# A change to a kernel

A Trainium2 kernel in raw Bass for eight cores. Each change is traced through the code before it is run; then its result is given, and at the end why.

## The inputs

From the reference program:

~~~python
kernel_name = 'mk_decoder_preln_d1_seqx_r8_e34ec3'
~~~

The reference program's inputs, by name, type and shape, before any split over the cores:

~~~text
x: float32 [16, 128, 256]
ctx_512: float32 [16, 128, 64]
L0_attn_W_qkv: float32 [256, 3072]
L0_attn_W_out: float32 [2048, 256]
L0_attn_s: float32 [1, 8, 4]
L0_xattn_Wq: float32 [2048, 256]
L0_xattn_w_kc_q: float32 [16, 128, 192]
L0_xattn_w_kc_kv: float32 [16, 128, 64]
L0_xattn_W_qr: float32 [16, 192, 64]
L0_xattn_W_kr: float32 [16, 64, 64]
L0_xattn_Wo: float32 [256, 2048]
L0_ffn_router_w: float32 [8, 256]
L0_ffn_norm_w: float32 [256]
L0_ffn_gate_w: float32 [8, 256, 128]
L0_ffn_up_w: float32 [8, 256, 128]
L0_ffn_down_w: float32 [8, 128, 256]
~~~

## The kernel

This version passes the check below. Parts that the changes do not touch are left out, as marked.

~~~python
import numpy as np
import concourse.bass as bass
from concourse import mybir
from contextlib import ExitStack
F32 = mybir.dt.float32
F32R = mybir.dt.float32r
I32 = mybir.dt.int32
ALU = mybir.AluOpType
ACT = mybir.ActivationFunctionType
AX = mybir.AxisListType
NCORES = 8
BATCHES = 16
NB = BATCHES // NCORES
P = 128
D = 256
DC = D // P
HD = 64
LN_EPS = 1e-5
RMS_EPS = 1e-6
MASKED = -3.0e38
SU, CU = 4, 2
SELF = NB * SU
UNITS = SELF + NB * CU
NSTAGE = 6
ROOT_MAGIC = 0x5f3759df
ALSO_TIMES = [HD ** -0.5, -1.0, 0.5]
RSTEPS = 8
WARM = (0, 0)
PROJ = ["k", "q0", "q1", "q2", "q3", "v"]
ROPED = ["k", "q0", "q1", "q2", "q3"]
NPROJ, NROPE = len(PROJ), len(ROPED)
ROPE_BUF = {"k": 0, "q0": 1, "q1": 2, "q2": 0, "q3": 2}
ROPE_BEFORE = {"k": 3 - NROPE, "q0": 1 - NROPE, "q1": 4 - NROPE, "q2": 0, "q3": 2}
SPLIT_OUT, SPLIT_FFN, NSPLIT = 6, 10, 16
POOL_HI = (4, 5)
EXPERT_ORDER = [4, 5, 0, 1, 2, 3]
EXPERT_STEP = {5: [0, 1], 7: [2, 3], 8: [4, 5]}
def self_inputs(n):
    b, u = divmod(n, SU)
    own = lambda *what: [(b, w) for w in what]
    next_ = lambda *what: [(b + 1, w) for w in what if b + 1 < NB]
    if n >= SELF:
        return [], [], []
    return [(own("q2", "q3") if b == 0 else own("q2"), own("q2"), own("q1")),
            (own("v") if b == 0 else own("q3", "v"), own("q3"), own("q2")),
            (next_("k", "q0"), next_("k", "q0"), own("q3")),
            (next_("q1"), next_("q1"), next_("k", "q0"))][u]
TURNS = [("ln", 0), ("k", 0), ("q0", 0)]
BANKS = [("proj", 0, s) for s in range(3)]
MID = {3: [("b", 0)], 5: [("at", 1)], 6: [("a", 1)]}
EARLY = {2: [("g", 1)], 5: [("a", 0)], 6: [("at", 3)]}
LATE = {1: [("g", 0)], 3: [("b", 1)], 4: [("at", 0)], 5: [("at", 2)], 6: [("a", 2)]}
for _n in range(7):
    _made, _, _turned = self_inputs(_n)
    _qk = [(_w, _b) for _b, _w in _turned] + ([("ln", 1)] if _n == 1 else [])
    _weights = [("p0", _n - 2), ("p1", _n - 2)] if _n >= 2 else []
    TURNS += _weights + _qk if _n == 3 else _qk + _weights
    TURNS += {5: [("kv", 0)]}.get(_n, [])
    _banks = [("proj", _b, PROJ.index(_w)) for _b, _w in _made]
    BANKS += (MID[3] + _banks if _n == 3 else _banks[:1] + MID.get(_n, []) + EARLY.get(_n, []) + _banks[1:])
    BANKS += LATE.get(_n, [])
TURNS += [("p0", 5), ("p1", 5), ("ln", 2), ("p0", 6), ("p1", 6), ("kv", 1), ("p0", 7), ("p1", 7), ("p0", 8), ("p1", 8),
          ("ln", 3), ("p0", 9), ("p1", 9), ("p0", 10), ("p1", 10), ("p0", 11), ("p1", 11),
          ("h", 0), ("h", 1), ("h", 2), ("h", 3)]
BANKS += [("a", 3), ("cq", 0), ("cq", 1), ("n", 0), ("n", 1), ("n", 2), ("n", 3), ("cq", 3),
          ("gate", 0), ("up", 0), ("gate", 2), ("up", 2)]
def decoder_layer(nc, x, ctx, wqkv, wout, sink, wqr_t, wkr_t, wkcq_t, wq, wkckv, wo_t, router, norm_w,
                  experts, ident, mask, rope, rope_c, tri, out):
    with ExitStack() as stack:
        def sb(name, shape, dt=F32):
            return stack.enter_context(nc.sbuf_tensor(name, shape, dt))
        def sem(name):
            return stack.enter_context(nc.semaphore(name))
        def bank(name):
            return stack.enter_context(nc.psum_tensor(name, [P, 512], F32))
        def over(name, shape, dt, host, skip):
            return nc.alloc_sbuf_tensor_at(name, shape, dt, offset=nc.lookup_mloc(host).addr + skip)
        stage = [sb(f"stage{i}", [P, 1024]) for i in range(NSTAGE)]
        big_w = [sb(f"big_w_{x}", [P, 6144], F32R) for x in ("hi", "lo")]
        wqkv_sb = [w[:].rearrange("p (s c n) -> p s c n", s=NPROJ, c=DC) for w in big_w]
        gate_sb = [w[:, 0:2048].rearrange("p (c n) -> p c n", c=DC) for w in big_w]
        up_sb = [w[:, 2048:4096].rearrange("p (c n) -> p c n", c=DC) for w in big_w]
        down_sb = [w[:, 4096:6144].rearrange("p (e n) -> p e n", e=8) for w in big_w]
        wout_sb = [sb(f"wout_{x}", [P, 16, D], F32R) for x in ("hi", "lo")]
# ... lines 85 to 92 left out
        fold_a = over("fold_a", [P, DC, 8, P], F32, "wqr_sb", 0)
# ... lines 94 to 105 left out
        X = sb("X", [P, NB, D])
# ... lines 107 to 174 left out
        a_done, a_out = sem("fold_a_done"), sem("fold_a_out")
# ... lines 176 to 185 left out
        def flat(t):
            return t[:].rearrange("p a b -> p (a b)")
        def landing(k):
            return stage[k % NSTAGE][:], (ld_stage[k % NSTAGE], 16 * (k // NSTAGE + 1))
        def split_place(k):
            if SPLIT_OUT <= k < SPLIT_FFN:
                return [flat(w)[:, (k - SPLIT_OUT) * 1024:(k - SPLIT_OUT + 1) * 1024] for w in wout_sb]
            k = k if k < SPLIT_OUT else EXPERT_ORDER[k - SPLIT_FFN]
            return [w[:, k * 1024:(k + 1) * 1024] for w in big_w]
        def split_hi(k):
            if k in POOL_HI:
                return w_hi_pool, POOL_HI.index(k) + 1
            return w_hi, k + 1 - sum(p < k for p in POOL_HI)
        def split_lo(k):
            if k < SPLIT_OUT:
                return qkv_lo, k + 1
            return (wout_lo, k - SPLIT_OUT + 1) if k < SPLIT_FFN else (expert_lo, k - SPLIT_FFN + 1)
        def turn_bank(*item):
            return turn_ps[TURNS.index(item) % 2]
        def proj_bank(*item):
            return proj_ps[BANKS.index(item) % 2]
        def wait_turn_bank(pe, *item):
# ... lines 208 to 215 left out
            elif kind[0] == "q":
                pe.wait_ge(q_ready, SU * which + int(kind[1]) + 1)
            elif kind == "p0":
                pe.wait_ge(p_t0_ready, which + 1)
# ... lines 220 to 225 left out
        def wait_proj_bank(pe, *item):
# ... lines 227 to 230 left out
            if kind == "proj" and PROJ[which] == "v":
                pe.wait_ge(v_out, BANKS[i][1] + 1)
            elif kind == "proj":
                pe.wait_ge(rot_done, NROPE * BANKS[i][1] + which + 1)
            else:
                free = {"g": g_out, "b": b_out, "at": at_out, "a": a_out, "n": n_out, "cq": cq_ready,
                        "gate": silu_ready, "up": up_read}[kind]
                pe.wait_ge(free, which + 1)
        def hidden_there(i):
            return (hidden_first, i + 1) if i < 2 else (hidden_ready, i - 1)
        def gate_bank(i):
            return proj_bank("gate", i) if i % 2 == 0 else score_ps[0]
        def up_bank(i):
            return proj_bank("up", i) if i % 2 == 0 else score_ps[1]
        def latent_query_bank(i):
            return score_ps[0] if i == CU else proj_bank("cq", i)
        def proj_scale(b, what):
            return ln_also[0][:, b:b + 1] if what[0] == "q" else ln_rs[0][:, b, 0:1]
        def norm_bank(k):
            return turn_bank("ln", k)[:, 0:D] if k < 2 * NB else y_ps[:, D:2 * D]
        def queries_of(n):
            return q_t[n % 2]
        def last_of_batch(n):
            return n in (SU - 1, SELF - 1, SELF + CU - 1, UNITS - 1)
        def first_of_batch(n):
            return n == 0 or last_of_batch(n - 1)
        def scaled_here(part, b):
            return part == 1 and b == 0
        def halves_of(n):
            return 2 if n >= UNITS - CU else 1
        def parts_done(n, half):
            return n + 1 if halves_of(n) == 1 else UNITS - CU + 2 * (n - UNITS + CU) + half + 1
        def heads_in(n, half):
            return slice(0, 8) if halves_of(n) == 1 else slice(4 * half, 4 * half + 4)
        def batch_of(n):
            return n // SU if n < SELF else (n - SELF) // CU
        def nothing():
            pass
        block = stack.enter_context(nc.Block())
        @block.sync
        def _(sp):
            def load_chunk(k, src):
                if k >= NSTAGE:
                    sp.wait_ge(*split_lo(k - NSTAGE))
                    if k - NSTAGE < NPROJ:
                        sp.wait_ge(projected, k - NSTAGE + 1)
                place, (loaded, _) = landing(k)
                sp.dma_start(place, src).then_inc(loaded, 16)
            def load_expert(i):
                load_chunk(SPLIT_FFN + i, experts[:, EXPERT_ORDER[i]])
# ... lines 281 to 299 left out
            for k in (1, 2):
                load_chunk(SPLIT_OUT + k, wout[:, k])
            sp.wait_ge(projected, NPROJ + PROJ.index("q0") + 1)
            sp.dma_start(wq_sb[:, 0:8], wq[:, 0:8]).then_inc(ld_wq[0], 16)
            load_chunk(SPLIT_OUT + 3, wout[:, 3])
            sp.wait_ge(g_done, 2)
            sp.dma_start(wo_sb[:], wo_t).then_inc(ld_wo, 16)
            load_expert(0)
            sp.wait_ge(projected, NPROJ + PROJ.index("q2") + 1)
            sp.dma_start(wq_sb[:, 8:16], wq[:, 8:16]).then_inc(ld_wq[1], 16)
            load_expert(1)
# ... lines 311 to 319 left out
        def _(pe):
            def turn(dst, src):
                return nc.tensor.transpose(dst, src, ident_sb[:])
            def accumulate(ps, pairs, start, stop, left_lo, between=nothing, right_lo=None):
# ... lines 324 to 335 left out
                return last
            def turn_norm(k):
                pe.wait_ge(xn_ready, k + 1)
                if k < 2 * NB:
                    wait_turn_bank(pe, "ln", k)
                else:
                    pe.wait_ge(x_added, k - NB + 1)
                ps = norm_bank(k)
                for c in range(DC):
                    last = turn(ps[:, c * P:(c + 1) * P], xn[k % 2][:, c * P:(c + 1) * P])
                last.then_inc(ln_turned, 1)
            def project(b, what):
                seq = PROJ.index(what)
                wait_proj_bank(pe, "proj", b, seq)
                if b == 0:
                    pe.wait_ge(xn_t_ready, 1)
                    place, loaded = landing(seq)
                    if seq == 0:
                        pe.wait_ge(ld_first, 16)
                    else:
                        pe.wait_ge(*loaded)
                    chunk = place.rearrange("p (c n) -> p c n", c=DC)
                    for c in range(DC):
                        if seq == 0 and c == 1:
                            pe.wait_ge(*loaded)
                        last = nc.tensor.matmul(proj_bank("proj", b, seq)[:], xn_whole[:, c, :], chunk[:, c, :],
                                                start=c == 0, stop=c == DC - 1)
                    last.then_inc(projected, 1)
                    return
                if seq == 0:
                    pe.wait_ge(xn_t_hi, b)
                pe.wait_ge(*split_hi(seq))
                accumulate(proj_bank("proj", b, seq)[:],
                           [([t[:, c, :] for t in xn_t[b]], [w[:, seq, c, :] for w in wqkv_sb]) for c in range(DC)],
                           True, True, (xn_t_ready, b + 1), right_lo=split_lo(seq)).then_inc(projected, 1)
            def turn_qk(b, what):
                pe.wait_ge(roped_done, b * NROPE + ROPED.index(what) + 1)
                wait_turn_bank(pe, what, b)
                ps = turn_bank(what, b)
                src = roped[ROPE_BUF[what]][:].rearrange("p a b c -> p (a b c)")
                for m in range(4):
                    last = turn(ps[:, m * P:(m + 1) * P], src[:, m * P:(m + 1) * P])
                last.then_inc(qk_turned, 1)
            def scores(n):
                b, u = batch_of(n), n % SU if n < SELF else 0
                if n < SELF:
                    pe.wait_ge(q_ready, n + 1)
                    if u == 0:
                        pe.wait_ge(k_ready, b + 1)
                else:
                    pe.wait_ge(cq_ready, n - SELF + 1)
                    pe.wait_ge(kv_ready, b + 1)
                if n:
                    pe.wait_ge(peaked, 2 * n)
                for m in range(4):
                    for j in range(2):
                        rows_j = slice(j * HD, (j + 1) * HD)
                        last = nc.tensor.matmul(score_ps[j][:, m * P:(m + 1) * P], queries_of(n)[rows_j, m, :],
                                                k_t[b][rows_j, u, :], start=True, stop=True)
                        if m == 3:
                            last.then_inc(scored, 1)
            def turn_weights(n, pieces=(), between=nothing):
                if halves_of(n) == 2:
                    for j in range(2):
                        if j == 1:
                            between()
                        wait_turn_bank(pe, f"p{j}", n)
                        pe.wait_ge(normed, parts_done(n, j))
                        if n == UNITS - 1 and j == 1:
                            pe.wait_ge(last_normed, 1)
                        for m in range(4):
                            last = turn(turn_bank(f"p{j}", n)[:, m * P:(m + 1) * P], probs[n % 4][:, 4 * j + m, :])
                        last.then_inc(p_turned, 1)
                    return
                pe.wait_ge(normed, n + 1)
                for j in range(2):
                    wait_turn_bank(pe, f"p{j}", n)
                    ps = turn_bank(f"p{j}", n)
                    for m in range(4):
                        last = turn(ps[:, m * P:(m + 1) * P], probs[n % 4][:, 4 * j + m, :])
                    last.then_inc(p_turned, 1)
                    if j == 0:
                        for piece, i in pieces:
                            fill[piece](i)
            def weigh_values(n):
                pe.wait_ge(p_t0_ready, n + 1)
                pe.wait_ge(p_t1_ready, n + 1)
                if n:
                    pe.wait_ge(o_ready, n)
                for j in range(2):
                    values = (v_n[n // SU][:, 2 * (n % SU) + j, :] if n < SELF else latents[:, batch_of(n), 0, :])
                    last = nc.tensor.matmul(pv_ps[j * HD:(j + 1) * HD, :], values, probs_t[j][:],
                                            start=True, stop=True)
                last.then_inc(pv_done, 1)
            def project_out(n):
                w = n % SU if n < SELF else (n - SELF) % CU
                weights = wout_sb if n < SELF else fold_n
                if n < SU:
                    pe.wait_ge(wout_lo, n + 1)
                if n >= SELF:
                    pe.wait_ge(n_out, 4)
                pe.wait_ge(o_hi, n + 1)
                if first_of_batch(n) and n:
                    pe.wait_ge(x_added, n // SU if n < SELF else NB + (n - SELF) // CU)
                if n == UNITS - CU:
                    pe.wait_ge(logit_read, 1)
                accumulate(y_ps[:, 0:D],
                           [([o[:, m, :] for o in head_out[n % 2]], [t[:, 4 * w + m, :] for t in weights])
                            for m in range(4)],
                           first_of_batch(n), last_of_batch(n), (o_ready, n + 1)).then_inc(o_used, 1)
            def head(i, j):
                return 8 * (i // 4) + 4 * j + i % 4
# ... lines 448 to 459 left out
            def fold_keys(v):
                wait_proj_bank(pe, "b", v)
                pe.wait_ge(g_out, v + 1)
                pe.wait_ge(ld_wkr, 16)
                for m in range(4):
                    last = nc.tensor.matmul(proj_bank("b", v)[:, m * P:(m + 1) * P], fold_g[v][:, m * P:(m + 1) * P],
                                            wkr_sb[:, 4 * v + m, :], start=True, stop=True)
                last.then_inc(b_done, 1)
            def fold_inputs(t):
                wait_proj_bank(pe, "at", t)
                pe.wait_ge(b_out, t // 2 + 1)
                pe.wait_ge(ld_wq[t // 2], 16)
                for i in range(2):
                    for j in range(2):
                        cols = slice(((2 * t + i) % 4) * P + j * HD, ((2 * t + i) % 4) * P + (j + 1) * HD)
                        last = nc.tensor.matmul(proj_bank("at", t)[j * HD:(j + 1) * HD, i * D:(i + 1) * D],
                                                fold_b[t // 2][:, cols], wq_sb[:, head(2 * t + i, j), :],
                                                start=True, stop=True)
                last.then_inc(at_done, 1)
            def turn_inputs(t):
                wait_proj_bank(pe, "a", t)
                pe.wait_ge(at_out, t + 1)
                for c in range(DC):
                    for i in range(2):
                        last = turn(proj_bank("a", t)[:, (2 * c + i) * P:(2 * c + i + 1) * P],
                                    fold_at[t % 2][:, i * D + c * P:i * D + (c + 1) * P])
                last.then_inc(a_done, 1)
            def fold_outputs(t):
                wait_proj_bank(pe, "n", t)
                pe.wait_ge(ld_wkckv, 16)
                pe.wait_ge(ld_wo, 16)
                for i in range(2):
                    for j in range(2):
                        h = head(2 * t + i, j)
                        last = nc.tensor.matmul(proj_bank("n", t)[j * HD:(j + 1) * HD, i * D:(i + 1) * D],
                                                wkckv_sb[:, h, :], wo_sb[:, h, :], start=True, stop=True)
                last.then_inc(n_done, 1)
            def latent_queries(i):
                b, u = divmod(i, CU)
                if u == 0:
                    pe.wait_ge(xn_t_ready, NB + b + 1)
                pe.wait_ge(a_out, 4)
                if i == CU:
                    pe.wait_ge(peaked, 2 * (SELF + CU) - 1)
                else:
                    wait_proj_bank(pe, "cq", i)
                for m in range(4):
                    for c in range(DC):
                        last = nc.tensor.matmul(latent_query_bank(i)[:, m * P:(m + 1) * P],
                                                fold_a[:, c, 4 * u + m, :], xn_tf[b][:, c, :],
                                                start=(c == 0), stop=(c == DC - 1))
                last.then_inc(cq_done, 1)
            def turn_latents(b):
                pe.wait_ge(kv_copied, 1)
                wait_turn_bank(pe, "kv", b)
                turn(turn_bank("kv", b)[:, 0:P], latents[:, b].rearrange("p a d -> p (a d)")).then_inc(kv_turned, 1)
            fill = {"g": fold_queries, "b": fold_keys, "at": fold_inputs, "a": turn_inputs, "n": fold_outputs,
                    "cq": latent_queries}
            def logits(b):
                pe.wait_ge(xn_t_ready, 2 * NB + b + 1)
                pe.wait_ge(rw_ready, 4)
                accumulate(y_ps[:, 0:8],
                           [([t[:, c, :] for t in xn_t[b]], [w[:, c, :] for w in router_w]) for c in range(DC)],
                           True, True, (xn_t_ready, 2 * NB + b + 1)).then_inc(logit_done, 1)
            def experts_gate(b, half):
                i, cols = 2 * b + half, slice(half * 512, (half + 1) * 512)
                if i == 0:
                    pe.wait_ge(expert_lo, 4)
                if half == 0:
                    pe.wait_ge(xn_t_hi, NB + b)
                    wait_proj_bank(pe, "gate", i)
                elif b == 0:
                    pe.wait_ge(peaked, 2 * UNITS)
                else:
                    pe.wait_ge(silu_ready, i - 1)
                accumulate(gate_bank(i)[:],
                           [([t[:, c, :] for t in xn_t[b]], [w[:, c, cols] for w in gate_sb]) for c in range(DC)],
                           True, True, (xn_t_ready, 2 * NB + b + 1)).then_inc(gate_done, 1)
            def experts_up(b, half, between=nothing):
                i, cols = 2 * b + half, slice(half * 512, (half + 1) * 512)
                if i == 0:
                    pe.wait_ge(expert_lo, 6)
                if half == 0:
                    wait_proj_bank(pe, "up", i)
                elif b == 0:
                    pe.wait_ge(peaked, 2 * UNITS)
                else:
                    pe.wait_ge(up_read, i - 1)
                accumulate(up_bank(i)[:],
                           [([t[:, c, :] for t in xn_t[b]], [w[:, c, cols] for w in up_sb]) for c in range(DC)],
                           True, True, (xn_t_ready, 2 * NB + b + 1), between).then_inc(up_done, 1)
            def turn_hidden(b, half):
                i = 2 * b + half
                pe.wait_ge(*hidden_there(i))
                wait_turn_bank(pe, "h", i)
                for e in range(4):
                    last = turn(turn_bank("h", i)[:, e * P:(e + 1) * P], hidden[i][:, e * P:(e + 1) * P])
                last.then_inc(h_turned, 1)
# ... lines 558 to 568 left out
            def keep_busy(count):
                for _ in range(count):
                    nc.tensor.matmul(y_ps[:, 0:P], no_mask[:], no_mask[:], start=True, stop=True)
# ... lines 572 to 586 left out
            turn_qk(0, "q2")
            turn_norm(1)
            project(0, "v")
            fold_queries(0)
            scores(2)
            turn_qk(0, "q3")
            project(1, "k")
            turn_weights(0)
            fold_queries(1)
            project(1, "q0")
            scores(3)
            weigh_values(0)
            turn_weights(1, [("b", 0)])
            turn_qk(1, "k")
            turn_qk(1, "q0")
            project(1, "q1")
            fold_keys(1)
            project_out(0)
            scores(4)
            turn_qk(1, "q1")
            weigh_values(1)
            project(1, "q2")
            turn_weights(2)
            fold_inputs(0)
            project_out(1)
            scores(5)
            turn_qk(1, "q2")
            weigh_values(2)
            project(1, "q3")
            turn_weights(3, [("at", 1)])
            turn_inputs(0)
            project(1, "v")
            fold_inputs(2)
            project_out(2)
            turn_latents(0)
            scores(6)
            turn_qk(1, "q3")
            weigh_values(3)
            turn_weights(4, [("a", 1)])
            fold_inputs(3)
            project_out(3)
            turn_inputs(2)
            scores(7)
            weigh_values(4)
            turn_weights(5, [("a", 3)])
            turn_norm(2)
            latent_queries(0)
            project_out(4)
            weigh_values(5)
            turn_weights(6)
            scores(8)
            project_out(5)
            latent_queries(1)
            turn_latents(1)
            weigh_values(6)
            turn_weights(7)
            scores(9)
            project_out(6)
            fold_outputs(0)
            weigh_values(7)
            fold_outputs(1)
            project_out(7)
            fold_outputs(2)
            turn_weights(8)
            fold_outputs(3)
            turn_norm(3)
            weigh_values(8)
            latent_queries(2)
            turn_weights(9)
            scores(10)
            weigh_values(9)
            project_out(8)
            project_out(9)
            latent_queries(3)
            turn_norm(4)
            turn_weights(10, between=lambda: scores(11))
            logits(0)
            experts_gate(0, 0)
            weigh_values(10)
            experts_up(0, 0)
            experts_gate(0, 1)
            turn_weights(11)
            project_out(10)
            weigh_values(11)
            experts_up(0, 1, lambda: project_out(11))
            turn_hidden(0, 0)
# ... lines 673 to 685 left out
        def _(dve):
            steps = [0]
            def then(ins):
                steps[0] += 1
                mine = steps[0]
                ins.then_inc(norm_step, 1)
                yield
                dve.wait_ge(norm_step, mine)
# ... lines 694 to 706 left out
            def statistics(k, b):
                nc.vector.bn_stats(ln_st[:, k, :], X[:, b, :]).then_inc(stats, 1)
            def center_tokens(k, b, scale=None):
                if k >= 2:
                    dve.wait_ge(ln_turned, k - 1)
                if k == NB:
                    dve.wait_ge(at_done, 2)
                nc.vector.tensor_scalar(xn[k % 2], X[:, b, :], ln_mv[:, k, 0:1], scale, ALU.subtract,
                                        *(() if scale is None else (ALU.mult,))).then_inc(xn_ready, 1)
            def also(part, seqs):
                nc.vector.tensor_scalar(ln_also[part][:, seqs], ln_rs[part][:, seqs, 0], ALSO_TIMES[part], None,
                                        ALU.mult).then_inc(scale_ready, 1)
# ... lines 719 to 730 left out
            def residual_and_norm(i):
                b, part = i % NB, 1 + i // NB
                k = NB + i
                dve.wait_ge(o_used, (SU * (i + 1)) if i < NB else SELF + CU * (i - NB + 1))
                nc.vector.tensor_tensor(X[:, b, :], y_ps[:, 0:D], X[:, b, :], ALU.add).then_inc(x_added, 1)
                yield
                dve.wait_ge(x_added, i + 1)
                statistics(k, b)
                yield
                dve.wait_ge(stats, k + 1)
                yield from then(nc.vector.bn_aggr(ln_mv[:, k, :], ln_st[:, k, :]))
                if not scaled_here(part, b):
                    center_tokens(k, b)
                own, rms = root[0][:, 0:1], root[0][:, 1:2]
                yield from then(nc.vector.tensor_scalar(own, ln_mv[:, k, 1:2], LN_EPS, None, ALU.add))
                if part == 2:
                    yield from then(nc.vector.reciprocal(rms, own))
                    nc.vector.tensor_scalar(ln_square[:, b:b + 1], rms, 2.0, None, ALU.mult)
                    yield from then(nc.vector.tensor_scalar(rms, rms, ln_mv[:, k, 1:2], RMS_EPS, ALU.mult, ALU.add))
                yield from inverse_root(ln_rs[part][:, b, 0:part], part)
                if scaled_here(part, b):
                    center_tokens(k, b, ln_rs[part][:, b, 0:1])
                if part == 2:
                    nc.vector.tensor_tensor(ln_both[:, b:b + 1], ln_rs[2][:, b, 0:1], ln_rs[2][:, b, 1:2], ALU.mult)
                also(part, slice(b, b + 1))
            def weave(chain, *others):
                for other in others:
                    next(chain, None)
                    other()
                for _ in chain:
                    pass
            def steps_of(chain, count):
                return [lambda: next(chain, None)] * count
            def low_half(dst, whole, hi):
                return nc.vector.tensor_tensor(dst, whole, hi.bitcast(F32), ALU.subtract)
            def split(k):
                dve.wait_ge(*split_hi(k))
                hi, lo = split_place(k)
                low_half(lo, landing(k)[0], hi).then_inc(split_lo(k)[0], 1)
            def take_tokens(k, hi_too=False):
                hi, lo = xn_t[k % 2]
                if hi_too:
                    dve.wait_ge(ln_turned, k + 1)
                    nc.vector.tensor_copy(flat(hi), norm_bank(k)).then_inc(xn_t_hi, 1)
                dve.wait_ge(xn_t_hi, k if k < NB else k - NB)
                low_half(flat(lo), norm_bank(k), flat(hi)).then_inc(xn_t_ready, 1)
# ... lines 777 to 788 left out
            def add_rotated(b, what):
                i = b * NROPE + ROPED.index(what)
                dve.wait_ge(rot_done, i + 1)
                dst = roped[ROPE_BUF[what]][:].rearrange("p h (t a) d -> p h t a d", a=2)[:, :, :, 0, :]
                for t in range(2):
                    last = nc.vector.tensor_tensor(dst[:, :, t, :], rot[i % 2][:, 0, :, t, :],
                                                   rot[i % 2][:, 1, :, 1 - t, :], ALU.add)
                last.then_inc(roped_done, 1)
            def peaks(n, others=(), middle=()):
                buf, u, masked = n % 4, n % SU, n < SELF
                if n >= 4:
                    dve.wait_ge(p_turned, 2 * (n - 3))
                b = batch_of(n)
                if masked:
                    dve.wait_ge(sink_ready, SU)
                elif not scaled_here(1, b):
                    dve.wait_ge(scale_ready, b + 2)
                for half in range(2):
                    dve.wait_ge(scored, 2 * n + half + 1)
                    nc.vector.memset(gate_keeper[:, 2 * buf + half:2 * buf + half + 1], 0.0)
                    for i in range(4):
                        h = 4 * half + i
                        last = nc.vector.tensor_tensor_reduce(
                            out=rows[buf][:, h, 1:P + 1], in0=score_ps[half][:, i * P:(i + 1) * P],
                            in1=(mask_sb if masked else no_mask)[:],
                            scale=-1.0 if masked or scaled_here(1, b) else ln_also[1][:, b:b + 1],
                            scalar=rows[buf][:, h, P + 1:P + 2] if masked else -MASKED,
                            op0=ALU.add, op1=ALU.min, accum_out=neg_peak[:, buf, h:h + 1])
                        if i == 3:
                            last.then_inc(peaked, 1)
                        if h < len(others):
                            others[h]()
                    for piece in middle if half == 0 else ():
                        piece()
            def inverse_sums(n, half=0):
                buf, heads = n % 4, heads_in(n, half)
                dve.wait_ge(exped, parts_done(n, half))
                nc.vector.reciprocal(inv_sum[:, buf, heads], row_sum[:, buf, heads])\
                    .then_inc(inv_ready, 1)
            def normalise_last():
                n = UNITS - 1
                dve.wait_ge(inv_ready, parts_done(n, 1))
                nc.vector.tensor_tensor(probs[n % 4][:, 6:8, :], probs[n % 4][:, 6:8, :],
                                        inv_sum[:, n % 4, 6:8][:, :, None].to_broadcast([P, 2, P]), ALU.mult)\
                    .then_inc(last_normed, 1)
            def take_weights(n, both=False):
                if n:
                    dve.wait_ge(pv_done, n)
                for j in range(2 if both else 1):
                    dve.wait_ge(p_turned, 2 * n + j + 1)
                    nc.vector.tensor_copy(probs_t[j][:], turn_bank(f"p{j}", n)[:])\
                        .then_inc((p_t0_ready, p_t1_ready)[j], 1)
            def take_heads(n):
                dve.wait_ge(o_hi, n + 1)
                hi, lo = head_out[n % 2]
                low_half(flat(lo), pv_ps[:], flat(hi)).then_inc(o_ready, 1)
            def fold_b_out(v):
                dve.wait_ge(b_done, v + 1)
                if v == 0:
                    dve.wait_ge(ln_turned, NB)
                else:
                    dve.wait_ge(qk_turned, NROPE + ROPED.index("q0") + 1)
                nc.vector.tensor_copy(fold_b[v][:], proj_bank("b", v)[:]).then_inc(b_out, 1)
            def fold_a_out(t):
                dve.wait_ge(a_done, t + 1)
                nc.vector.tensor_copy(fold_a[:, :, 2 * t:2 * t + 2, :],
                                      proj_bank("a", t)[:].rearrange("p (c i k) -> p c i k", c=DC, i=2))\
                    .then_inc(a_out, 1)
            def fold_n_out(t):
                dve.wait_ge(n_hi, t + 1)
                hi, lo = [flat(w)[:, t * 512:(t + 1) * 512] for w in fold_n]
                low_half(lo, proj_bank("n", t)[:], hi).then_inc(n_out, 1)
            def router_weights():
                dve.wait_ge(ld_ffn, 16 * 3)
# ... lines 863 to 871 left out
                def step(ins):
                    k[0] += 1
                    mine = b * RSTEPS + k[0]
                    ins.then_inc(r_step, 1)
                    yield
                    dve.wait_ge(r_step, mine)
# ... lines 878 to 901 left out
            def gate_silu(b, half):
                i = 2 * b + half
                dve.wait_ge(gate_tanh, i + 1)
                nc.vector.scalar_tensor_tensor(out=gate_s[i], in0=gate_t[i], scalar=1.0,
                                               in1=gate_bank(i)[:], op0=ALU.add, op1=ALU.mult)\
                    .then_inc(silu_ready, 1)
# ... lines 908 to 917 left out
            def weigh_gates():
                dve.wait_ge(silu_ready, 2 * NB)
                by_expert = gate_s[3].rearrange("p (e t) -> p e t", e=4)
                nc.vector.tensor_tensor(by_expert, by_expert, r_cw[1][:, 4:8][:, :, None].to_broadcast([P, 4, P]),
                                        ALU.mult).then_inc(gates_weighed, 1)
            def take_hidden(b, half):
                dve.wait_ge(h_t_hi, 2 * b + half + 1)
                hi, lo = hidden_t[half]
                low_half(flat(lo), turn_bank("h", 2 * b + half)[:], flat(hi)).then_inc(h_t_ready, 1)
            def expert_residual(b):
                dve.wait_ge(down_done, 2 * b + 2)
                nc.vector.tensor_tensor(X[:, b, :], (pv_ps, y_ps)[b][:, 0:D], X[:, b, :], ALU.add)\
                    .then_inc(y_added, 1)
# ... lines 931 to 964 left out
            fold_b_out(1)
            peaks(4)
            take_heads(1)
            inverse_sums(3)
            take_weights(2)
            rotate(1, "q2")
            peaks(5)
            take_heads(2)
            inverse_sums(4)
            take_weights(3)
            rotate(1, "q3")
            fold_a_out(0)
            peaks(6)
            take_heads(3)
            inverse_sums(5)
            take_weights(4)
            fold_a_out(1)
            weave(residual_and_norm(0))
            fold_a_out(3)
            inverse_sums(6)
            peaks(7, middle=[lambda: take_heads(4)])
            take_heads(5)
            inverse_sums(7)
            peaks(8)
            take_heads(6)
            take_weights(7)
            inverse_sums(8)
            peaks(9)
            fold_n_out(0)
            take_heads(7)
            fold_n_out(1)
            weave(residual_and_norm(1), nothing, nothing, nothing, lambda: inverse_sums(9), nothing, nothing,
                  lambda: fold_n_out(2), nothing, lambda: fold_n_out(3), nothing)
            take_heads(8)
            take_weights(9)
            peaks(10)
            take_heads(9)
            inverse_sums(10)
            norm_2, router_0 = residual_and_norm(2), router(0)
            for _ in range(4):
# ... lines 1005 to 1030 left out
        def _(act):
            def split(k):
                place, loaded = landing(k)
                if k == 0:
                    act.wait_ge(ld_first, 16)
                act.wait_ge(*loaded)
                if k >= SPLIT_FFN:
                    act.wait_ge(projected, NB * NPROJ)
                nc.scalar.activation(split_place(k)[0], place, ACT.Copy).then_inc(w_hi, 1)
            def take_tokens(k):
                act.wait_ge(ln_turned, k + 1)
                if k == 0 or NB <= k < 2 * NB:
                    nc.scalar.activation(flat(xn_tf[k % 2] if k else xn_whole), norm_bank(k), ACT.Copy)\
                        .then_inc(xn_t_ready, 1)
                else:
                    nc.scalar.activation(flat(xn_t[k % 2][0]), norm_bank(k), ACT.Copy)\
                        .then_inc(xn_t_hi, 1)
            def take_plain(b, what):
                seq = PROJ.index(what)
                act.wait_ge(projected, b * NPROJ + seq + 1)
                act.wait_ge(scale_ready, 1)
                ps = proj_bank("proj", b, seq)
                scale = proj_scale(b, what)
                if what == "v":
                    nc.scalar.activation(v_n[b][:].rearrange("p a b -> p (a b)"), ps[:], ACT.Copy, scale=scale)\
                        .then_inc(v_out, 1)
                    return
                if b * NROPE + ROPE_BEFORE[what] >= 0:
                    act.wait_ge(qk_turned, b * NROPE + ROPE_BEFORE[what] + 1)
                dst = roped[ROPE_BUF[what]][:].rearrange("p h (t a) d -> p h t a d", a=2)[:, :, :, 1, :]
                src = ps[:].rearrange("p (h t a d) -> p h t a d", t=2, a=2, d=16)[:, :, :, 1, :]
                nc.scalar.activation(dst, src, ACT.Copy, scale=scale).then_inc(plain_out, 1)
            def take_qk(b, what):
                act.wait_ge(qk_turned, b * NROPE + ROPED.index(what) + 1)
                ps = turn_bank(what, b)
                if what == "k":
                    nc.scalar.activation(flat(k_t[b]), ps[:], ACT.Copy).then_inc(k_ready, 1)
                else:
                    n = b * SU + int(what[1])
                    if n >= 2:
                        act.wait_ge(scored, 2 * n - 2)
                    nc.scalar.activation(flat(q_t[n % 2]), ps[:], ACT.Copy).then_inc(q_ready, 1)
            def take_latents(b):
                act.wait_ge(kv_turned, b + 1)
                act.wait_ge(scored, 2 * SU * (b + 1))
                nc.scalar.activation(k_t[b][:, 0, :], turn_bank("kv", b)[:, 0:P], ACT.Copy).then_inc(kv_ready, 1)
            def take_latent_queries(i):
                act.wait_ge(cq_done, i + 1)
                act.wait_ge(scored, 2 * (SELF + i) - 2)
                nc.scalar.activation(flat(queries_of(SELF + i)), latent_query_bank(i)[:], ACT.Copy)\
                    .then_inc(cq_ready, 1)
            def exponentials(n, between, early=nothing):
                buf = n % 4
                count = P + 1 if n < SELF else P
                act.wait_ge(peaked, 2 * n + 1)
                for h in range(8):
                    if h == 2:
                        early()
                    if h == 4:
                        between()
                        act.wait_ge(peaked, 2 * n + 2)
                    last = nc.scalar.activation(rows[buf][:, h, 0:count], rows[buf][:, h, 1:1 + count], ACT.Exp,
                                                bias=neg_peak[:, buf, h:h + 1], scale=-1.0,
                                                accum_out=row_sum[:, buf, h:h + 1])
                    if h == 7 or (h == 3 and halves_of(n) == 2):
                        last.then_inc(exped, 1)
            def take_weights(n, both=False):
                if n:
                    act.wait_ge(pv_done, n)
                if both:
                    act.wait_ge(p_turned, 2 * n + 1)
                    nc.scalar.activation(probs_t[0][:], turn_bank("p0", n)[:], ACT.Copy).then_inc(p_t0_ready, 1)
                act.wait_ge(p_turned, 2 * n + 2)
                nc.scalar.activation(probs_t[1][:], turn_bank("p1", n)[:], ACT.Copy).then_inc(p_t1_ready, 1)
            def take_heads(n):
                act.wait_ge(pv_done, n + 1)
                if n >= 2:
                    act.wait_ge(o_used, n - 1)
                nc.scalar.activation(flat(head_out[n % 2][0]), pv_ps[:], ACT.Copy).then_inc(o_hi, 1)
            def fold_g_out(v):
                act.wait_ge(g_done, v + 1)
                nc.scalar.activation(fold_g[v][:], proj_bank("g", v)[:], ACT.Copy).then_inc(g_out, 1)
            def fold_at_out(t):
                act.wait_ge(at_done, t + 1)
                if t < 2:
                    act.wait_ge(b_done, 2)
                else:
                    act.wait_ge(a_done, t - 1)
                nc.scalar.activation(fold_at[t % 2][:], proj_bank("at", t)[:], ACT.Copy).then_inc(at_out, 1)
            def fold_a_out(t):
                act.wait_ge(a_done, t + 1)
                nc.scalar.activation(fold_a[:, :, 2 * t:2 * t + 2, :],
                                     proj_bank("a", t)[:].rearrange("p (c i k) -> p c i k", c=DC, i=2), ACT.Copy)\
                    .then_inc(a_out, 1)
            def fold_n_out(t):
                act.wait_ge(n_done, t + 1)
                act.wait_ge(o_used, SU + t // 2 + 1)
                nc.scalar.activation(flat(fold_n[0])[:, t * 512:(t + 1) * 512], proj_bank("n", t)[:], ACT.Copy)\
                    .then_inc(n_hi, 1)
            def router_exp(b):
                act.wait_ge(r_arg_ready, b + 1)
                nc.scalar.activation(r_exp[:], r_arg[:], ACT.Exp).then_inc(r_exped, 1)
            def gate_tanhs(b, half):
                act.wait_ge(gate_done, 2 * b + half + 1)
                act.wait_ge(scale_ready, NB + b + 2)
                nc.scalar.activation(gate_t[2 * b + half], gate_bank(2 * b + half)[:], ACT.Tanh,
                                     scale=ln_also[2][:, b:b + 1]).then_inc(gate_tanh, 1)
            def scale_up(b, half):
                i = 2 * b + half
                act.wait_ge(up_done, i + 1)
                act.wait_ge(r_ready, b + 1)
                for e in range(4):
# ... lines 1143 to 1146 left out
            def take_hidden(b, half):
                i = 2 * b + half
                act.wait_ge(h_turned, i + 1)
                if b:
                    act.wait_ge(down_done, i - 1)
                nc.scalar.activation(flat(hidden_t[half][0]), turn_bank("h", i)[:], ACT.Copy).then_inc(h_t_hi, 1)
            nc.scalar.dma_start(ident_sb[:], ident).then_inc(ld_ident, 16)
            nc.scalar.dma_start(rope_sb[:], rope).then_inc(ld_rope, 16)
# ... lines 1155 to 1167 left out
            exponentials(0, lambda: take_plain(0, "q3"), lambda: take_plain(0, "q2"))
            take_qk(0, "q2")
            take_tokens(1)
            exponentials(1, lambda: take_plain(0, "v"))
            fold_g_out(0)
            take_qk(0, "q3")
            split(SPLIT_OUT)
            exponentials(2, nothing, lambda: take_plain(1, "k"))
            fold_g_out(1)
            take_plain(1, "q0")
            split(SPLIT_OUT + 1)
            take_heads(0)
            take_weights(1, both=True)
            def third_unit():
                take_qk(1, "k")
                take_qk(1, "q0")
                take_plain(1, "q1")
            exponentials(3, third_unit)
            split(SPLIT_OUT + 2)
            take_qk(1, "q1")
            take_heads(1)
            def fourth_unit():
                take_plain(1, "q2")
                take_weights(2)
            exponentials(4, fourth_unit)
            fold_at_out(0)
            split(SPLIT_OUT + 3)
            take_qk(1, "q2")
            take_heads(2)
            def fifth_unit():
                take_plain(1, "q3")
                fold_at_out(1)
                take_weights(3)
            exponentials(5, fifth_unit)
            take_plain(1, "v")
            take_latents(0)
            fold_at_out(2)
            for i in (0, 1):
                split(SPLIT_FFN + i)
            take_qk(1, "q3")
            take_heads(3)
            def sixth_unit():
                take_weights(4)
                fold_at_out(3)
            exponentials(6, sixth_unit)
            fold_a_out(2)
            take_heads(4)
            take_weights(5, both=True)
            take_tokens(2)
            split(SPLIT_FFN + 2)
            def first_queries():
                take_latent_queries(0)
                split(SPLIT_FFN + 3)
                take_heads(5)
            exponentials(7, first_queries)
            take_weights(6, both=True)
            for i in (4, 5):
                split(SPLIT_FFN + i)
            take_latent_queries(1)
            take_latents(1)
            exponentials(8, lambda: take_heads(6))
            take_weights(7)
            fold_n_out(0)
            take_heads(7)
            fold_n_out(1)
            exponentials(9, nothing)
            take_weights(8, both=True)
            take_tokens(3)
# ... lines 1236 to 1285 left out
            def split(k):
                pool.wait_ge(*split_hi(k))
                if k >= SPLIT_FFN and EXPERT_ORDER[k - SPLIT_FFN] < 4:
                    pool.wait_ge(at_done, 4)
                hi, lo = split_place(k)
                for part in range(4):
                    cols = slice(256 * part, 256 * (part + 1))
                    last = nc.gpsimd.tensor_tensor(lo[:, cols], landing(k)[0][:, cols], hi[:, cols].bitcast(F32),
                                                   ALU.subtract)
                last.then_inc(split_lo(k)[0], 1)
            def high_half(k):
                pool.wait_ge(*landing(k)[1])
                nc.gpsimd.tensor_copy(split_place(k)[0], landing(k)[0]).then_inc(w_hi_pool, 1)
            def place_sinks(u):
                nc.gpsimd.tensor_scalar(rows[u][:, :, P + 1].rearrange("p (j m) -> p m j", j=2),
                                        sink_sb[:, 8 * u:8 * u + 8].rearrange("p (m j) -> p m j", j=2), -1.0, None,
                                        ALU.mult).then_inc(sink_ready, 1)
            def gate_times_up(half):
                pool.wait_ge(silu_ready, half + 1)
                pool.wait_ge(up_read, half + 1)
                nc.gpsimd.tensor_tensor(hidden[half], gate_s[half], up_w[half], ALU.mult).then_inc(hidden_first, 1)
# ... lines 1307 to 1363 left out
    def rows(w):
        return w.reshape(-1, P, *w.shape[1:]).swapaxes(0, 1)
# ... lines 1366 to 1392 left out
def kernel(**inputs):
# ... lines 1394 to 1400 left out
    for name, a in laid_out.items():
# ... lines 1402 to 1404 left out
        args[name] = nc.dram_tensor(f"in_{name}", shares[0].shape, mybir.dt.from_np(a.dtype),
                                    kind="ExternalInput").ap()
    args["out"] = nc.dram_tensor("out_y", (NB, P, D), F32, kind="ExternalOutput").ap()
# ... lines 1408 to 1411 left out
~~~

## The check

Each version is built for the chip and then run in the instruction-level simulator with its race detector on. The run must end, and the outputs must be finite and agree with the reference within bounds. A version can fail by a data race, a semaphore race, a deadlock, NaN or inf, wrong values, a read of memory that it has not written, or a refusal by the build. The simulator fills memory that was never written with NaN and refuses most reads of bytes that still belong to an earlier tile. The race detector takes semaphore waits and drains, with what follows from them, as order. Queue order serves between TensorE's matmuls and transposes, except in the row-tile case below; on another engine it does not order a compute instruction's write after an earlier compute instruction's read, whatever the distance. It also counts as data races, when nothing orders them, two engines on one PSUM bank and 32-partition quadrant, reads included; two matmuls from different row tiles of one tiling mode into one bank and quadrant; and two Pool instructions in which different Q7 cores both read or both write the same 16 partitions, the cores being counted from each operand's start partition. A wait on an engine's compute instruction covers its earlier compute instructions. Most reads of SBUF or PSUM bytes last written under another tensor's name are refused, padding included.

## Change 1, to the kernel above

~~~diff
--- before.py
+++ after.py
@@ -35,35 +35,16 @@
 POOL_HI = (4, 5)
 EXPERT_ORDER = [4, 5, 0, 1, 2, 3]
 EXPERT_STEP = {5: [0, 1], 7: [2, 3], 8: [4, 5]}
-def self_inputs(n):
-    b, u = divmod(n, SU)
-    own = lambda *what: [(b, w) for w in what]
-    next_ = lambda *what: [(b + 1, w) for w in what if b + 1 < NB]
-    if n >= SELF:
-        return [], [], []
-    return [(own("q2", "q3") if b == 0 else own("q2"), own("q2"), own("q1")),
-            (own("v") if b == 0 else own("q3", "v"), own("q3"), own("q2")),
-            (next_("k", "q0"), next_("k", "q0"), own("q3")),
-            (next_("q1"), next_("q1"), next_("k", "q0"))][u]
-TURNS = [("ln", 0), ("k", 0), ("q0", 0)]
-BANKS = [("proj", 0, s) for s in range(3)]
-MID = {3: [("b", 0)], 5: [("at", 1)], 6: [("a", 1)]}
-EARLY = {2: [("g", 1)], 5: [("a", 0)], 6: [("at", 3)]}
-LATE = {1: [("g", 0)], 3: [("b", 1)], 4: [("at", 0)], 5: [("at", 2)], 6: [("a", 2)]}
-for _n in range(7):
-    _made, _, _turned = self_inputs(_n)
-    _qk = [(_w, _b) for _b, _w in _turned] + ([("ln", 1)] if _n == 1 else [])
-    _weights = [("p0", _n - 2), ("p1", _n - 2)] if _n >= 2 else []
-    TURNS += _weights + _qk if _n == 3 else _qk + _weights
-    TURNS += {5: [("kv", 0)]}.get(_n, [])
-    _banks = [("proj", _b, PROJ.index(_w)) for _b, _w in _made]
-    BANKS += (MID[3] + _banks if _n == 3 else _banks[:1] + MID.get(_n, []) + EARLY.get(_n, []) + _banks[1:])
-    BANKS += LATE.get(_n, [])
-TURNS += [("p0", 5), ("p1", 5), ("ln", 2), ("p0", 6), ("p1", 6), ("kv", 1), ("p0", 7), ("p1", 7), ("p0", 8), ("p1", 8),
-          ("ln", 3), ("p0", 9), ("p1", 9), ("p0", 10), ("p1", 10), ("p0", 11), ("p1", 11),
-          ("h", 0), ("h", 1), ("h", 2), ("h", 3)]
-BANKS += [("a", 3), ("cq", 0), ("cq", 1), ("n", 0), ("n", 1), ("n", 2), ("n", 3), ("cq", 3),
-          ("gate", 0), ("up", 0), ("gate", 2), ("up", 2)]
+TURNS = [("ln", 0), ("k", 0), ("q0", 0), ("q1", 0), ("q2", 0), ("ln", 1), ("q3", 0), ("p0", 0), ("p1", 0),
+         ("p0", 1), ("p1", 1), ("k", 1), ("q0", 1), ("q1", 1), ("p0", 2), ("p1", 2), ("q2", 1), ("p0", 3), ("p1", 3),
+         ("kv", 0), ("q3", 1), ("p0", 4), ("p1", 4), ("p0", 5), ("p1", 5), ("ln", 2), ("p0", 6), ("p1", 6), ("kv", 1),
+         ("p0", 7), ("p1", 7), ("p0", 8), ("p1", 8), ("ln", 3), ("p0", 9), ("p1", 9), ("p0", 10), ("p1", 10),
+         ("p0", 11), ("p1", 11), ("h", 0), ("h", 1), ("h", 2), ("h", 3)]
+BANKS = [("proj", 0, s) for s in range(6)] + [
+    ("g", 0), ("proj", 1, 0), ("g", 1), ("proj", 1, 1), ("b", 0), ("proj", 1, 2), ("b", 1),
+    ("at", 0), ("proj", 1, 3), ("at", 1), ("proj", 1, 4), ("a", 0), ("proj", 1, 5), ("at", 2), ("a", 1), ("at", 3),
+    ("a", 2), ("a", 3), ("cq", 0), ("cq", 1), ("n", 0), ("n", 1), ("n", 2), ("n", 3), ("cq", 3),
+    ("gate", 0), ("up", 0), ("gate", 2), ("up", 2)]
 def decoder_layer(nc, x, ctx, wqkv, wout, sink, wqr_t, wkr_t, wkcq_t, wq, wkckv, wo_t, router, norm_w,
                   experts, ident, mask, rope, rope_c, tri, out):
     with ExitStack() as stack:
@@ -498,7 +479,7 @@
                 b, u = divmod(i, CU)
                 if u == 0:
                     pe.wait_ge(xn_t_ready, NB + b + 1)
-                pe.wait_ge(a_out, 4)
+                pe.wait_ge(a_out, 4 if u else 2)
                 if i == CU:
                     pe.wait_ge(peaked, 2 * (SELF + CU) - 1)
                 else:
@@ -603,53 +584,54 @@
             fold_keys(1)
             project_out(0)
             scores(4)
+            weigh_values(1)
+            fold_inputs(0)
             turn_qk(1, "q1")
-            weigh_values(1)
             project(1, "q2")
             turn_weights(2)
-            fold_inputs(0)
             project_out(1)
             scores(5)
+            weigh_values(2)
+            fold_inputs(1)
             turn_qk(1, "q2")
-            weigh_values(2)
             project(1, "q3")
-            turn_weights(3, [("at", 1)])
+            turn_weights(3)
             turn_inputs(0)
             project(1, "v")
-            fold_inputs(2)
             project_out(2)
             turn_latents(0)
             scores(6)
+            weigh_values(3)
+            fold_inputs(2)
             turn_qk(1, "q3")
-            weigh_values(3)
             turn_weights(4, [("a", 1)])
-            fold_inputs(3)
             project_out(3)
-            turn_inputs(2)
             scores(7)
             weigh_values(4)
-            turn_weights(5, [("a", 3)])
+            fold_inputs(3)
+            turn_weights(5, [("a", 2)])
             turn_norm(2)
+            project_out(4)
+            turn_inputs(3)
             latent_queries(0)
-            project_out(4)
-            weigh_values(5)
             turn_weights(6)
             scores(8)
-            project_out(5)
+            weigh_values(5)
             latent_queries(1)
             turn_latents(1)
-            weigh_values(6)
+            project_out(5)
             turn_weights(7)
             scores(9)
+            weigh_values(6)
+            fold_outputs(0)
             project_out(6)
-            fold_outputs(0)
             weigh_values(7)
             fold_outputs(1)
+            turn_weights(8)
             project_out(7)
+            turn_norm(3)
             fold_outputs(2)
-            turn_weights(8)
             fold_outputs(3)
-            turn_norm(3)
             weigh_values(8)
             latent_queries(2)
             turn_weights(9)
@@ -980,9 +962,10 @@
             take_weights(4)
             fold_a_out(1)
             weave(residual_and_norm(0))
-            fold_a_out(3)
             inverse_sums(6)
             peaks(7, middle=[lambda: take_heads(4)])
+            fold_a_out(2)
+            fold_a_out(3)
             take_heads(5)
             inverse_sums(7)
             peaks(8)
@@ -1117,11 +1100,6 @@
                 else:
                     act.wait_ge(a_done, t - 1)
                 nc.scalar.activation(fold_at[t % 2][:], proj_bank("at", t)[:], ACT.Copy).then_inc(at_out, 1)
-            def fold_a_out(t):
-                act.wait_ge(a_done, t + 1)
-                nc.scalar.activation(fold_a[:, :, 2 * t:2 * t + 2, :],
-                                     proj_bank("a", t)[:].rearrange("p (c i k) -> p c i k", c=DC, i=2), ACT.Copy)\
-                    .then_inc(a_out, 1)
             def fold_n_out(t):
                 act.wait_ge(n_done, t + 1)
                 act.wait_ge(o_used, SU + t // 2 + 1)
@@ -1184,34 +1162,32 @@
                 take_plain(1, "q1")
             exponentials(3, third_unit)
             split(SPLIT_OUT + 2)
-            take_qk(1, "q1")
             take_heads(1)
             def fourth_unit():
+                fold_at_out(0)
+                take_qk(1, "q1")
                 take_plain(1, "q2")
                 take_weights(2)
             exponentials(4, fourth_unit)
-            fold_at_out(0)
             split(SPLIT_OUT + 3)
-            take_qk(1, "q2")
             take_heads(2)
             def fifth_unit():
+                fold_at_out(1)
+                take_qk(1, "q2")
                 take_plain(1, "q3")
-                fold_at_out(1)
                 take_weights(3)
             exponentials(5, fifth_unit)
             take_plain(1, "v")
             take_latents(0)
-            fold_at_out(2)
             for i in (0, 1):
                 split(SPLIT_FFN + i)
-            take_qk(1, "q3")
             take_heads(3)
             def sixth_unit():
+                fold_at_out(2)
                 take_weights(4)
-                fold_at_out(3)
-            exponentials(6, sixth_unit)
-            fold_a_out(2)
+            exponentials(6, sixth_unit, lambda: take_qk(1, "q3"))
             take_heads(4)
+            fold_at_out(3)
             take_weights(5, both=True)
             take_tokens(2)
             split(SPLIT_FFN + 2)
~~~

### Trace

1. The hunks in order.
 - The TURNS and BANKS generators become literal lists, which set the turn_ps and proj_ps parity.
 - `latent_queries` waits `a_out` at 2 for u=0 and at 4 for u=1.
 - The PE program moves weigh_values, fold_inputs, turn_inputs, project_out, fold_outputs and turn_norm(3).
 - DVE takes fold_a_out(2) and (3) after peaks(7).
 - ACT loses its fold_a_out.
 - ACT moves fold_at_out(0..3) and take_qk(1, q1..q3) inside or around exponentials.

2. Does BANKS match PE issue order? Indices: proj0 0–5, g0 6, k1 7, g1 8, q0 9, b0 10, q1 11, b1 12, at0 13, q2 14, at1 15, q3 16, a0 17, v 18, at2 19, a1 20, at3 21, a2 22, a3 23, cq0 24, cq1 25, n0 26. From fold_queries(0) on, PE issues g0, k, g1, q0, b0 (inside turn_weights(1)), q1, b1, at0, q2, at1, q3, a0, v, at2, a1 (inside turn_weights(4)), at3, a2 (inside turn_weights(5)), a3, cq0, cq1, n0..n3. The two agree item for item.

3. TURNS: q1(1) 13, p0/p1(2) 14–15, q2 16, p(3) 17–18, kv0 19, q3 20, p(4) 21–22, p(5) 23–24, ln2 25, p(6) 26–27, kv1 28, p(7) 29–30, p(8) 31–32, ln3 33. PE issues turn_qk q1, weights 2, q2, weights 3, latents 0, q3, weights 4, 5, norm 2, weights 6, latents 1, weights 7, 8, norm 3. The order is the same. The lines that find the predecessor in the two bank waits are left out; parity makes it index i-2.

4. Does `a_out` at 2 cover cq0? With u=0 the reads are `fold_a[:, c, 4 * u + m, :]`, entries 0–3, written by t=0 and t=1. All four increments now come from DVE in order 0,1,2,3, so the value 2 means exactly those two. With ACT's fold_a_out gone, no other printed engine increments it. cq1 reads entries 4–7 and waits for 4; cq2 and cq3 follow. In addition cq0's bank was a2's, so it waits for 3. Closed.

5. First trip of the waits, unit 4. After scores(4), PE does weigh_values(1), which needs p_t at 2 (ACT take_weights(1, both), earlier) and o_ready 1. Then at0 takes q1's bank (rot_done 8). ACT in exponentials(4) does fold_at_out(0) (at_done 1, b_done 2), then take_qk q1, then take_plain q2. PE gives at0, turn q1, project q2 (b1's bank, b_out 2, made before peaks(4)). turn_weights(2) j=1 needs q1's bank, q_ready 6, which ACT supplies before its take_weights(2). DVE take_heads(1) needs pv_done 2 through ACT's earlier take_heads(1). No cycle.

6. Unit 5: PE runs scores(5), weigh 2, at1, turn q2, project q3, weights 3, a0, v. ACT runs fold_at_out(1), take_qk q2, take_plain q3, take_weights(3): the same sequence. For q3, `qk_turned` must reach 5+2+1=8, which is q1's turn and is earlier. v takes q3's bank, rot_done 10, from rotate(1, "q3") after DVE take_weights(3). That needs p_turned 7, which precedes v.

7. Unit 6: PE runs scores(6), weigh 3, at2, turn q3, weights 4 with a1. at2 takes a0's bank, a_out 1, by DVE before peaks(6). ACT's early take_qk(1, q3) at h=2 needs the turn of q3, behind at2, which needs nothing from exponentials(6). Its `scored` 12 is scores(5). Then come fold_at_out(2) (a_done 1) and take_weights(4). turn_weights(4) j=1 needs q_ready 8, already given. a1 takes v's bank; take_plain(1, "v") is earlier.

8. Can unit 7 close a cycle? DVE: residual 0 (o_used 4, project_out(3)), inverse_sums(6), peaks(7) with take_heads(4), then fold_a_out(2) and (3). PE: scores(7), weigh 4, at3, weights 5 with a2, norm 2, project_out(4), a3, cq0. ACT: take_heads(4), fold_at_out(3) (at_done 4, a_done 2), take_weights(5, both), take_tokens(2), exponentials(7). take_heads(4) in DVE needs weigh 4, behind scores(7) only. a3 needs at_out 4 and o_ready 5, both given before DVE blocks on a_done 4. cq0 then gets a_out 3 and xn_t_ready 3. ACT's take_latent_queries(0) is served.

9. ACT take_heads(5) inside exponentials(7) now needs PE past weights 6 and scores(8). Those need normed 7 (inverse_sums(6), before peaks(7)), the ln2 bank (take_tokens(2), earlier), peaked 16, cq_ready 1 and kv_ready 1. None lies behind take_heads(5). Pool's expert-3 split needs ACT's split(13), before take_heads(5). turn_latents(1) takes p0(6)'s bank, p_t0 7, made by ACT take_weights(6) after pv_done 6; weigh 5 precedes it on PE.

10. Unit 8: ACT take_heads(6) needs weigh 6, after project_out(5), weights 7 and scores(9). These need o_ready 6, normed 8, kv_ready 2 (ACT, before exponentials(8)), peaked 18 and cq_ready 2. DVE reaches take_heads(6) only after peaks(8). n0 takes cq0's bank, free.

11. The tail: weights 8 needs inverse_sums(8) and p_t 8, both earlier. residual 1 needs o_used 8, issued right after. center_tokens(3) comes in the fourth step of the weave, before inverse_sums(9) and fold_n_out(2). turn_norm(3) takes p0(8)'s bank, supplied by ACT take_weights(8, both) before take_tokens(3). n2 and n3 follow, before DVE's fold_n_out(2) could starve them. ACT's fold_n_out(2) is left out; it must come after take_tokens(3), or not before it in the printed part.

12. Buffer reuse: fold_at[0] is rewritten at t=2 behind a_done 1, and fold_at[1] at t=3 behind a_done 2. center_tokens(2) keeps at_done 2. fold_n writes keep o_used SU+t//2+1. Pool's low halves keep at_done 4. pv_ps keeps `o_ready, n`, and q_t keeps its `scored` waits. A doubt: turn_inputs(3) now follows turn_norm(2), so take_tokens(2) may write xn_tf[0] while fold_at[1] is still being read. That matters only if they share bytes; the allocations are left out and prove nothing either way.

13. PSUM: the Trainium skill's page "PSUM — Partial Sum Buffer" says two engines on one bank and quadrant collide, reads included. a2's bank 0 is reused by cq0 behind a_out 3, a3's bank 1 by cq1 behind a_out 4. DVE's copy of PSUM fp32 to SBUF is legal, and it wrote fold_a already.

14. Weighing: every printed wait resolves and both lists match issue order. The riskiest new access is cq0 reading fold_a before all four parts exist, closed by DVE being the only in-order incrementer of a_out. The remaining risk is a hidden overlay. The forecast is a pass.

Verdict before the run: it passes the check (chance of passing: 82 in 100).

### Result

The version passed the check.

## Why change 1 passed

A near version deadlocked:

~~~text
DeadlockException: Deadlock detected!
simulate(): machine quiescent with 24 timeline(s) still parked — deadlock:
  core 0 I-122: parked on SemWait { wait: SyncWait { sync_type: semaphore, id: 194, ant_name: Some("y_added"), wait_mode: sem_ge_imm, wait_value: Some(1), wait_reg: None }, receive_overhead_ns: 0 }
  core 0 I-1421: parked on SemWait { wait: SyncWait { sync_type: semaphore, id: 164, ant_name: Some("fold_a_done"), wait_mode: sem_ge_imm, wait_value: Some(4), wait_reg: None }, receive_overhead_ns: 7 }
[cut]
~~~

From that version to this one:

~~~diff
--- before.py
+++ after.py
@@ -480,5 +480,5 @@
                 if u == 0:
                     pe.wait_ge(xn_t_ready, NB + b + 1)
-                pe.wait_ge(a_out, 4)
+                pe.wait_ge(a_out, 4 if u else 2)
                 if i == CU:
                     pe.wait_ge(peaked, 2 * (SELF + CU) - 1)
@@ -963,7 +963,8 @@
             fold_a_out(1)
             weave(residual_and_norm(0))
-            fold_a_out(3)
             inverse_sums(6)
             peaks(7, middle=[lambda: take_heads(4)])
+            fold_a_out(2)
+            fold_a_out(3)
             take_heads(5)
             inverse_sums(7)
@@ -1100,9 +1101,4 @@
                     act.wait_ge(a_done, t - 1)
                 nc.scalar.activation(fold_at[t % 2][:], proj_bank("at", t)[:], ACT.Copy).then_inc(at_out, 1)
-            def fold_a_out(t):
-                act.wait_ge(a_done, t + 1)
-                nc.scalar.activation(fold_a[:, :, 2 * t:2 * t + 2, :],
-                                     proj_bank("a", t)[:].rearrange("p (c i k) -> p c i k", c=DC, i=2), ACT.Copy)\
-                    .then_inc(a_out, 1)
             def fold_n_out(t):
                 act.wait_ge(n_done, t + 1)
@@ -1189,11 +1185,9 @@
             def sixth_unit():
                 fold_at_out(2)
-                take_qk(1, "q3")
                 take_weights(4)
-            exponentials(6, sixth_unit)
+            exponentials(6, sixth_unit, lambda: take_qk(1, "q3"))
             take_heads(4)
             fold_at_out(3)
             take_weights(5, both=True)
-            fold_a_out(2)
             take_tokens(2)
             split(SPLIT_FFN + 2)
~~~

The tightest spot is unit 4's output. PE issues `project_out(4)`, then `turn_inputs(3)`. The first needs `(o_ready, n + 1)`, which is 5, and only DVE's `take_heads(4)`, inside `peaks(7, middle=[lambda: take_heads(4)])`, supplies it. DVE's `fold_a_out(3)` waits `a_done` at 4, which `turn_inputs(3)` raises. In this version it stands after `peaks(7)`, so `o_ready` reaches 5 first, PE gets through to `turn_inputs(3)`, and the count comes.

The near version had `fold_a_out(3)` before `inverse_sums(6)` and `peaks(7)`. DVE waited for `a_done` 4, PE waited for `o_ready` 5, and DVE could not reach `take_heads(4)`. The message shows I-1421 parked on `fold_a_done` at value 4, which in that version is this wait. PE's half of the cycle is in the cut part and follows from the code. The `y_added` entry is likely a wait downstream.

The older kernel kept `fold_a_out(3)` early safely because `turn_weights(5, [("a", 3)])` issued that turn before `project_out(4)`.

The rule comes from the code: each engine's waits block its later instructions, so a wait must not stand ahead of what its producer needs. The other edits between the two versions do not close or open this cycle.

On a chip. No chip run of this version is shown, and a pass in the simulator leaves that open.

The trace in hindsight. The forecast was right. Step 8 decided it: it ran DVE, PE and ACT together and found `o_ready` 5 given before DVE blocks on `a_done` 4, exactly the edge the near version lacked. Steps 3 to 11 and 13 use the bank rule of the left-out lines of `wait_turn_bank` and `wait_proj_bank`. Step 9's claim about the Pool split and step 11's about ACT's `fold_n_out(2)` rest on left-out program order. The pass settles, for the simulator only, step 12's doubt about `fold_at[1]` and `xn_tf[0]`. No second fault was named.

To carry over. When a producer is moved later on one engine, as `turn_inputs(3)` was moved behind `project_out(4)`, check that the consumer's wait on the other engine comes after everything the instructions now ahead of that producer need from it.
